# A change to a kernel

A Trainium2 kernel in raw Bass. Each change is traced through the code before it is run; then its result is given, and at the end why.

## The inputs

The reference program's inputs, by name, type and shape:

~~~text
x: float32 [4, 256, 128]
ctx_1024: float32 [4, 512, 128]
mask_Bx1xSxS2_ik1: int32 [4, 1, 256, 512]
mask_BxS2_bf1: bool [4, 512]
mask_Bx1xSxS2_bf0: bool [4, 1, 256, 512]
L0_attn_Wq: float32 [128, 128]
L0_attn_Wk: float32 [128, 128]
L0_attn_Wv: float32 [128, 128]
L0_attn_Wo: float32 [128, 128]
L0_attn_lambda_q1: float32 [8]
L0_attn_lambda_k1: float32 [8]
L0_attn_lambda_q2: float32 [8]
L0_attn_lambda_k2: float32 [8]
L0_xattn_W_fc: float32 [128, 128]
L0_xattn_b_fc: float32 [128]
L0_ffn_w_router: float32 [8, 128]
L0_ffn_W1: float32 [8, 512, 128]
L0_ffn_b1: float32 [8, 512]
L0_ffn_W2: float32 [8, 128, 512]
L0_ffn_b2: float32 [8, 128]
L0_ffn_Ws1: float32 [512, 128]
L0_ffn_bs1: float32 [512]
L0_ffn_Ws2: float32 [128, 512]
L0_ffn_bs2: float32 [128]
L1_attn_W_qkv: float32 [128, 384]
L1_attn_b_qkv: float32 [384]
L1_attn_W_out: float32 [128, 128]
L1_attn_b_out: float32 [128]
L1_attn_w_sur: float32 [128]
L1_attn_b_sur: float32 []
L1_attn_threshold: float32 []
L1_xattn_Wq: float32 [128, 128]
L1_xattn_bq: float32 [128]
L1_xattn_Wk: float32 [128, 128]
L1_xattn_bk: float32 [128]
L1_xattn_Wv: float32 [128, 128]
L1_xattn_bv: float32 [128]
L1_xattn_Wo: float32 [128, 128]
L1_xattn_bo: float32 [128]
L1_ffn_Wr: float32 [128, 8]
L1_ffn_Wg: float32 [8, 128, 256]
L1_ffn_Wu: float32 [8, 128, 256]
L1_ffn_Wd: float32 [8, 256, 128]
L1_ffn_Sg: float32 [128, 256]
L1_ffn_Su: float32 [128, 256]
L1_ffn_Sd: float32 [256, 128]
L2_attn_in_proj_weight: float32 [384, 128]
L2_attn_in_proj_bias: float32 [384]
L2_attn_gamma: float32 [1, 1, 384]
L2_attn_linear_alpha: float32 [1, 1, 128]
L2_attn_linear_gamma: float32 [1, 1, 128]
L2_attn_out_proj_weight: float32 [128, 128]
L2_attn_out_proj_bias: float32 [128]
L2_xattn_w_concat: float32 [128, 128]
L2_ffn_w_gate: float32 [352, 128]
L2_ffn_w_up: float32 [352, 128]
L2_ffn_w_down: float32 [128, 352]
L3_attn_queries: float32 [128, 128]
L3_xattn_wq_w: float32 [128, 128]
L3_xattn_wq_b: float32 [128]
L3_xattn_wk_w: float32 [128, 128]
L3_xattn_wk_b: float32 [128]
L3_xattn_wv_w: float32 [128, 128]
L3_xattn_wv_b: float32 [128]
L3_xattn_wo_w: float32 [128, 128]
L3_xattn_wo_b: float32 [128]
L3_xattn_ln_g: float32 [128]
L3_xattn_ln_b: float32 [128]
L3_ffn_router_w: float32 [8, 128]
L3_ffn_w1: float32 [8, 512, 128]
L3_ffn_b1: float32 [8, 512]
L3_ffn_w2: float32 [8, 128, 512]
L3_ffn_b2: float32 [8, 128]
~~~

## The kernel

This version passes the check below. Parts that the changes do not touch are left out, as marked.

~~~python
from collections import deque
from contextlib import ExitStack
import numpy as np
import concourse.bass as bass
from concourse import mybir
ALU = mybir.AluOpType
ACT = mybir.ActivationFunctionType
AX = mybir.AxisListType.X
F32 = mybir.dt.float32
BF16 = mybir.dt.bfloat16
I32 = mybir.dt.int32
U8 = mybir.dt.uint8
P = 128
B, S, S2, E = 4, 256, 512, 128
H, D = 16, 8
TPB = S // P
NT = B * TPB
NC = B * S2 // P
TOK = B * S
CTX = B * S2
PAIRS = H // 2
SLOT = 64
COLS = 32
GROUP = P // COLS
PARTS = [(0, 0), (1, 0), (2, 0), (0, 1), (1, 1), (0, 2)]
QUERY_RUNS = [(0, 3), (3, 2), (5, 1)]
ROW_MASK = len(PARTS) * D
ROW_MAX = ROW_MASK + 1
K_SCORE = ROW_MASK + 1
K_EXP = ROW_MAX + 3
BIG = float(2 ** 66)
LN_EPS = 1e-5
NE = 8
FH = 512
FJ = FH // P
F1 = 256
F1J = F1 // P
F2 = 352
F2J = (F2 + P - 1) // P
FP4_BLOCK = 16
VA = H * (D + 1)
WARM = 16
LEAD = 2
DV0 = 16
H0 = 8
LAMBDA_INIT = 0.8 - 0.6 * float(np.exp(-0.3))
MOE_SCALE = 1.0 / float(np.sqrt(1 + 2 / NE))
RSQRT8 = 1.0 / float(np.sqrt(8.0))
RSQRT128 = 1.0 / float(np.sqrt(128.0))
DK3 = float(np.float32(np.sqrt(np.float16(8.0)))) + 1e-8
def columns(parts):
    at, n = {}, 0
    for name, width in parts:
        at[name] = (n, width)
        n += width
    return at, n
KEEP_AT, KEEP_N = columns([
    ("ident", P), ("blockdiag", P), ("rev", NE),
    ("L0x_fcT", E), ("L0f_router", NE), ("L1a_qkv", 3 * E + 1), ("L1a_out", E),
    ("L1x_qT", E), ("L1x_kT", E), ("L1x_vT", E), ("L1x_oT", E), ("L1f_router", NE),
    ("L2a_inT", 3 * E), ("L2a_outT", E), ("L2x_T", E), ("L3a_q", E),
    ("L3x_qT", E), ("L3x_kvT", 2 * E), ("L3x_oT", E), ("L3f_router", NE),
    ("L0f_b1", NE * FJ), ("L0f_bs1", FJ), ("L3f_b1", NE * FJ),
    ("L1x_bq", 1), ("L1x_bk", 1), ("L3x_bq", 1),
])
L0A_AT, L0A_N = columns([("qT", E), ("qpT", E), ("kT", E), ("kpT", E), ("vT", E), ("oT", E),
                         ("qcos", S), ("qsin", S), ("kcos", S), ("ksin", S)])
ROW_AT, ROW_N = columns([
    ("L0x_b", E), ("L1a_bqkv", 3 * E + 1), ("L1a_bout", E), ("L1x_bv", E), ("L1x_bo", E),
    ("L2a_bin", 3 * E), ("L2a_gamma", 3 * E), ("L2a_alpha", E), ("L2a_bout", E), ("L2a_lgamma", E),
    ("L3x_bkv", 2 * E), ("L3x_bo", E), ("L3x_g", E), ("L3x_b", E),
    ("lq1", D), ("lk1", D), ("lq2", D), ("lk2", D), ("thr", 1),
])
FFN_N = 9 * FH + 9 * FJ * E
class Lane:
    def __init__(self, engine, sem):
        self.engine, self.sem, self.count, self.seen = engine, sem, 0, {}
    def mark(self, instruction):
        instruction.then_inc(self.sem, 1)
        self.count += 1
        return (self.sem, self.count)
    def wait(self, *marks):
        for sem, value in marks:
            if self.seen.get(id(sem), 0) < value:
                self.engine.wait_ge(sem, value)
                self.seen[id(sem)] = value
    def step(self, instruction):
        m = self.mark(instruction)
        self.wait(m)
        return m
class Transfers:
    def __init__(self, sem):
        self.sem, self.count = sem, 0
    def start(self, lane, dst, src):
        lane.engine.dma_start(dst, src).then_inc(self.sem, 16)
        self.count += 16
    def done(self):
        return (self.sem, self.count)
class Slot:
    def __init__(self, ap):
        self.ap, self.freed = ap, ()
class Ring:
    def __init__(self, slots):
        self.slots, self.n = slots, 0
    def held(self):
        return self.slots[self.n % len(self.slots)].freed is None
    def take(self, lane):
        slot = self.slots[self.n % len(self.slots)]
        self.n += 1
        lane.wait(*slot.freed)
        slot.freed = None
        return slot
def decoder(nc, d, out, stop_after="L3f"):
    with ExitStack() as ctx:
        build(nc, d, out, ctx, stop_after)
def build(nc, d, out, ctx, stop_after):
    def sb(name, shape, dt=F32):
        return ctx.enter_context(nc.sbuf_tensor(name, shape, dt))
    every_transfer = []
    def transfers(name):
        t = Transfers(ctx.enter_context(nc.semaphore("dma_" + name)))
        every_transfer.append(t)
        return t
    def lane(engine, name):
        return Lane(engine, ctx.enter_context(nc.semaphore(name)))
    pe, dve, act, pool, sp = nc.tensor, nc.vector, nc.scalar, nc.gpsimd, nc.sync
    PE, V, A, G, Q = (lane(pe, "pe_done"), lane(dve, "dve_done"), lane(act, "act_done"),
                      lane(pool, "pool_done"), lane(sp, "sp_done"))
# ... lines 129 to 131 left out
    qT = sb("qT", [P, TOK])
    q_stack = sb("q_stack", [P, B, PAIRS, S], BF16)
    self_stack = sb("self_stack", [P, PAIRS, TOK], BF16)
    ctx_stack = sb("ctx_stack", [P, PAIRS, CTX], BF16)
    parts = sb("parts", [P, 3, TOK], BF16)
    ffn_w = sb("ffn_w", [P, FFN_N])
# ... lines 138 to 142 left out
    kv3 = sb("kv3", [P, B, E])
    ident_b = sb("ident_b", [P, P], BF16)
    far_b = sb("far_b", [P, P], BF16)
    stats = sb("stats", [P, NT, 6])
    mv = sb("mv", [P, NT, 2])
    rstd = sb("rstd", [P, NT])
    mx = sb("mx", [P, B, 2, PAIRS, TPB])
    mparts = sb("mparts", [P, 3, 2 * TPB * PAIRS], BF16)
    mT = sb("mT", [96, B, P], BF16)
    rsum = sb("rsum", [P, 2, TPB, GROUP])
    gates = sb("gates", [P, NT, NE + 1])
    gatesT = parts[:].rearrange("p s t -> p (s t)").bitcast(F32)[0:NE + 1, 0:TOK]
    b2 = sb("b2", [NE + 1, 2, E])
    small = sb("small", [P, 4, 2 * TPB * PAIRS])
    lam = sb("lam", [P, 8])
    lam8 = sb("lam8", [P, 2, D])
# ... lines 159 to 166 left out
    def kp(name, lo=0, n=None):
        a, w = KEEP_AT[name]
        return keep[:, a + lo:a + lo + (w - lo if n is None else n)]
    def rw(name):
        a, w = ROW_AT[name]
        return rows[:, a:a + w]
    def l0w(name):
        a, w = L0A_AT[name]
        return ffn_w[:, a:a + w]
    def wk(lo, n):
        return work[:, lo:lo + n]
    outT = wk(12288 - 2 * S, 2 * S).rearrange("p (g t) -> p g t", g=2)
    ps_a = [ctx.enter_context(nc.psum_tensor(f"ps_a{i}", [P, 512], F32)) for i in range(2)]
    ps_t = [ctx.enter_context(nc.psum_tensor(f"ps_t{i}", [P, 2, 512], F32)) for i in range(2)]
    ps_v = ctx.enter_context(nc.psum_tensor("ps_v", [P, 512], F32))
    ps_m = ctx.enter_context(nc.psum_tensor("ps_m", [P, 2, S], F32))
    one = Ring([Slot(t[:]) for t in ps_a])
    two = Ring([Slot(t[:]) for t in ps_t])
    outs = Ring([Slot(ps_v[:, 0:S])])
    misc = Ring([Slot(ps_m[:, 0, :])])
    q_scr = nc.dram_tensor("q_scr", (H, 3, D, TOK), BF16)
    k_scr = nc.dram_tensor("k_scr", (H, 3, D, TOK), BF16)
    c_scr = nc.dram_tensor("c_scr", (H, 3, D, CTX), BF16)
    kx_scr = nc.dram_tensor("kx_scr", (H, 3, D, CTX), BF16)
    m_scr = nc.dram_tensor("m_scr", (2, NC, P), BF16)
    v_scr = nc.dram_tensor("v_scr", (2, P, NC * H * (D + 1)), F32)
# ... lines 193 to 197 left out
    t_ctx.start(Q, wk(0, 2048).rearrange("p (t f) -> p t f", t=NC), d["ctx_1024"].rearrange("b (j p) f -> p (b j) f", p=P))
    t_bf.start(Q, ident_b[:], d["const_bf16"][0])
    t_bf.start(Q, far_b[:], d["const_bf16"][1])
    t_rows.start(Q, rows[:], d["rows"][0:1, :].broadcast_to([P, ROW_N]))
# ... lines 202 to 205 left out
    G.mark(pool.memset(halves[:, 1:2], 0.5))
    q_set = G.mark(pool.memset(q_stack[:], 1.0))
    self_set = G.mark(pool.memset(self_stack[:], 1.0))
    va0_set = G.mark(pool.memset(ffn_w[:, L0A_N:L0A_N + NT * H0 * (DV0 + 1) + COLS], 1.0))
# ... lines 210 to 226 left out
    A.wait(lam_sum)
    lam_exp = A.mark(act.activation(lam[:, 2:4], lam[:, 0:2], ACT.Exp))
    V.wait(lam_exp)
    V.step(dve.tensor_tensor(lam[:, 4:5], lam[:, 3:4], lam[:, 2:3], ALU.subtract))
    V.step(dve.tensor_scalar(lam[:, 5:6], lam[:, 4:5], -LAMBDA_INIT, None, ALU.add))
    background = deque()
    def spawn(task):
        background.append(task)
        return task
    def tick():
        for task in list(background):
            if next(task, "end") == "end":
                background.remove(task)
    def claim(ring, lane_):
        while ring.held():
            yield
        return ring.take(lane_)
    def warm(n):
        slot = take(outs, PE)
        for _ in range(n):
            m = pe.matmul(ps_v[:], ident_b[:], far_b[:].unsqueeze(1).broadcast_to([P, 4, P]),
                          start=True, stop=True)
        slot.freed = (PE.mark(m),)
    def take(ring, lane_):
        while ring.held():
            tick()
        return ring.take(lane_)
    room_held = set()
    def hold(room):
        while room in room_held:
            yield
        room_held.add(room)
    release = room_held.remove
    def finish(task):
        while task in background:
            tick()
    def await_prologue(b):
        while b not in prologue_done:
            tick()
        finish(prologue_done.pop(b))
    def evacuate(turn, dst, src, ready):
        if turn % 2:
            A.wait(ready)
            return A.mark(act.copy(dst, src))
        V.wait(ready)
        return V.mark(dve.tensor_copy(dst, src))
    lifter = [A]
    def lift(dst, src, ready, scale=1.0):
        lifter[0].wait(*ready)
        if lifter[0] is A:
            return A.mark(act.activation(dst, src, ACT.Copy, scale=scale))
        return V.mark(dve.tensor_scalar(dst, src, scale, None, ALU.mult))
    def power(dst, src, exponent, ready):
        e = halves[:, 0:1] if exponent < 0 else halves[:, 1:2]
        G.wait(ready)
        return G.mark(pool.tensor_tensor(dst, src, e.broadcast_to(list(src.shape)), ALU.pow))
    def tiles(b):
        return range(b * TPB, (b + 1) * TPB)
    def cols(b):
        return slice(b * S, (b + 1) * S)
    xn_ready, xnT_ready, prologue_done = {}, {}, {}
    def statistics(src, b):
        for t in tiles(b):
            m = V.mark(dve.bn_stats(stats[:, t, :], src[:, t, :]))
        V.wait(m)
        for t in tiles(b):
            m = V.mark(dve.bn_aggr(mv[:, t, :], stats[:, t, :]))
        V.wait(m)
        r = rstd[:, b * TPB:(b + 1) * TPB]
        m = V.mark(dve.tensor_scalar(r, mv[:, b * TPB:(b + 1) * TPB, 1], LN_EPS, None, ALU.add))
        return power(r, r, -0.5, m)
    def normalised(src, b, rooted):
        V.wait(rooted)
        for t in tiles(b):
            m = V.mark(dve.tensor_scalar(xn[:, t, :], src[:, t, :], mv[:, t, 0:1], rstd[:, t:t + 1],
                                         ALU.subtract, ALU.mult))
        return m
    def norm(b, bias_row=None, turn=True, dst=None, scale=1.0):
# ... lines 305 to 308 left out
        bias_added[b] = ()
        if bias_row is not None:
            G.wait(m)
            for t in tiles(b):
                g = G.mark(pool.tensor_tensor(x[:, t, :], x[:, t, :], bias_row, ALU.add))
            bias_added[b] = (g,)
        if turn:
            yield
            yield from turn_batch(b, xn, xnT if dst is None else dst, m, scale)
    def turn_batch(b, src, dst, ready, scale=1.0):
        slot = yield from claim(misc, PE)
        PE.wait(ready)
        for i, t in enumerate(tiles(b)):
            m = PE.mark(pe.transpose(slot.ap[:, i * P:(i + 1) * P], src[:, t, :], ident))
        yield
        xnT_ready[b] = m = lift(dst[:, cols(b)], slot.ap, [m], scale)
        slot.freed = (m,)
    def project_batch(b, dst, w, bias, scale, ready):
        slot = yield from claim(misc, PE)
        PE.wait(ready)
        m = PE.mark(pe.matmul(slot.ap, w, xnT[:, cols(b)], start=True, stop=True))
        yield
        A.wait(m)
        m = A.mark(act.activation(dst[:, cols(b)], slot.ap, ACT.Identity, bias=bias, scale=scale))
        slot.freed = (m,)
        projected[b] = m
    bias_added, projected = {}, {}
    def split(src, dst, ready, dst_free=()):
        V.wait(*ready)
        V.wait(*dst_free)
        V.step(dve.tensor_copy(dst[:, 0, :], src))
        V.step(dve.tensor_tensor(src, src, dst[:, 0, :], ALU.subtract))
        V.step(dve.tensor_copy(dst[:, 1, :], src))
        V.step(dve.tensor_tensor(src, src, dst[:, 1, :], ALU.subtract))
        return V.mark(dve.tensor_copy(dst[:, 2, :], src))
    def write_parts(t, scr, src, lo, n, ready):
        Q.wait(ready)
        for s in range(3):
            t.start(Q, scr[:, s, :, lo:lo + n], src[:, s, :])
        return t.done()
    def fill_queries(t, b, written, free):
        Q.wait(written, *free)
        for parity in range(2):
            heads = q_scr[:, :, :, cols(b)].rearrange("(h two) s d t -> two (s d) h t", two=2)[parity]
            for block, n in QUERY_RUNS:
                p0 = parity * SLOT + block * D
                t.start(Q, q_stack[p0:p0 + n * D, b, :, :], heads[0:n * D])
        return t.done()
    def fill_keys(t, scr, stack, lo, n, written, free):
        Q.wait(written, *free)
        for parity in range(2):
            heads = scr[:, :, :, lo:lo + n].rearrange("(h two) s d t -> two (s d) h t", two=2)[parity]
            for block, (_, part) in enumerate(PARTS):
                p0 = parity * SLOT + block * D
                t.start(Q, stack[p0:p0 + D, :, lo:lo + n], heads[part * D:(part + 1) * D])
        return t.done()
    def fill_mask_row(t, stack, row):
        for parity in range(2):
            p0 = parity * SLOT + ROW_MASK
            n = stack.shape[-1]
            src = row.rearrange("t p -> (t p)")[0:n].rearrange("(o h n) -> o h n", o=1, h=1)
            t.start(Q, stack[p0:p0 + 1, :, :], src.broadcast_to([1, PAIRS, n]))
    state = {"q_free": [(q_set,)] * B, "self_free": (self_set,), "ctx_free": (), "parts_free": [()] * B,
             "x": [t_x.done()] * B, "vaug_free": (), "ffn_free": ()}
# ... lines 373 to 376 left out
    t_maxrow = [transfers(f"maxrow{b}") for b in range(B)]
    def queries(b, ready):
        m = split(qT[:, cols(b)], parts[:, :, cols(b)], ready, state["parts_free"][b])
        yield
        written = write_parts(t_write[b], q_scr, parts[:, :, cols(b)], b * S, S, m)
        state["parts_free"][b] = (written,)
        q_filled[b] = fill_queries(t_fill[b], b, written, state["q_free"][b])
    def self_keys(b, kT, ready):
        m = split(kT[:, cols(b)], parts[:, :, cols(b)], ready, state["parts_free"][b])
        yield
        written = write_parts(t_kwrite[b], k_scr, parts[:, :, cols(b)], b * S, S, m)
        state["parts_free"][b] = (written,)
        k_filled[b] = fill_keys(t_kfill[b], k_scr, self_stack, b * S, S, written, state["self_free"])
    q_filled, k_filled = {}, {}
    def head_slot(h):
        return h % 2 * SLOT, h // 2
    def max_to_stack(b, m, max_ready):
        col = mx[:, b, :, :, :].rearrange("p a h q -> p (a h q)")
        V.wait(m)
        V.step(dve.tensor_copy(mparts[:, 0, :], col))
        V.step(dve.tensor_tensor(col, col, mparts[:, 0, :], ALU.subtract))
        V.step(dve.tensor_copy(mparts[:, 1, :], col))
        V.step(dve.tensor_tensor(col, col, mparts[:, 1, :], ALU.subtract))
        m = V.mark(dve.tensor_copy(mparts[:, 2, :], col))
        yield
        slot = yield from claim(misc, PE)
        PE.wait(m)
        ps = slot.ap[0:96, 0:64].bitcast(BF16)
        m = PE.mark(pe.transpose(ps, mparts[:].rearrange("p s c -> p (s c)"), ident_b[:]))
        yield
        V.wait(m, t_maxrow[b].done())
        m = V.mark(dve.tensor_copy(mT[:, b, :], ps))
        slot.freed = (m,)
        Q.wait(m)
        for s in range(3):
            for parity in range(2):
                r = (s * 2 + parity) * TPB * PAIRS
                p0 = parity * SLOT + ROW_MAX + s
                t_maxrow[b].start(Q, q_stack[p0:p0 + 1, b, :, :].rearrange("o h (q t) -> o (h q) t", q=TPB),
                                  mT[r:r + TPB * PAIRS, b, :])
        max_ready[b] = t_maxrow[b].done()
    def turn_group(b, g, slot, ready, weigh, close, following):
        o = outT[:, g % 2, :]
        m = lift(o, slot.ap, [ready, *outT_free[g % 2]])
        slot.freed = (m,)
        yield
        slot = yield from claim(misc, PE)
        PE.wait(m)
        for q in range(TPB):
            m = PE.mark(pe.transpose(slot.ap[:, q * P:(q + 1) * P], o[:, q * P:(q + 1) * P], ident))
        outT_free[g % 2] = (m,)
        yield
        V.wait(m)
        m = weigh(b, g, slot.ap.rearrange("p (q j e) -> p q j e", q=TPB, e=COLS), rsum[:, g % 2, :, :])
        slot.freed = (m,)
        if g == H // GROUP - 1:
            yield
            yield from close(b, m)
            if following:
                prologue_done[b] = spawn(following(b))
    def attention(k_stack, nk, values, dv, k_ready, v_ready, weigh, close, following, add_mask=None,
                  pt_at=(4096, 7)):
        nkt = nk // P
        units = nkt // 2
        pts = Ring([Slot(wk(pt_at[0] + i * 1024, 1024).rearrange("p (a k q) -> p a k q", a=2, k=2))
                    for i in range(pt_at[1])])
        max_ready, held = {}, {}
        def maxima(step, part):
            b, pair = divmod(step, PAIRS)
            if pair == 0 and part == 0:
                await_prologue(b)
                if b == 0:
                    warm(WARM)
                PE.wait(q_filled[b], k_ready(b))
            slots = []
            for i in range(2 if nk == S2 else 1):
                slot = take(one, PE)
                parity = i if nk == S2 else part
                p0 = parity * SLOT
                for q in ([part] if nk == S2 else range(TPB)):
                    lo = 0 if nk == S2 else q * nk
                    m = PE.mark(pe.matmul(slot.ap[:, lo:lo + nk], q_stack[p0:p0 + K_SCORE, b, pair, q * P:(q + 1) * P],
                                          k_stack[p0:p0 + K_SCORE, pair, b * nk:(b + 1) * nk],
                                          start=True, stop=True))
                slots.append((slot, parity, m))
            for slot, parity, m in slots:
                V.wait(m)
                if add_mask:
                    m = V.mark(dve.tensor_tensor_reduce(
                        slot.ap, slot.ap, add_mask[0][:, b * TPB + part, :], 1.0, -3e38,
                        ALU.add, ALU.max, mx[:, b, parity, pair, part:part + 1]))
                elif nk == S2:
                    m = V.mark(dve.tensor_reduce(mx[:, b, parity, pair, part:part + 1], slot.ap,
                                                 AX, ALU.max, negate=True))
                else:
                    m = V.mark(dve.tensor_reduce(mx[:, b, parity, pair, :],
                                                 slot.ap.rearrange("p (i k) -> p i k", k=nk),
                                                 AX, ALU.max, negate=True))
                slot.freed = (m,)
            if pair == PAIRS - 1 and part == 1:
                if add_mask:
                    V.wait(m)
                    c = mx[:, b, :, :, :].rearrange("p a h q -> p (a h q)")
                    m = V.mark(dve.tensor_scalar(c, c, -1.0, None, ALU.mult))
                spawn(max_to_stack(b, m, max_ready))
        def exps(step, unit):
            b, pair = divmod(step, PAIRS)
            while b not in max_ready:
                tick()
            slot = take(two, PE)
            PE.wait(max_ready[b])
            for i in range(2):
                k = 2 * unit + i
                for parity in range(2):
                    p0 = parity * SLOT
                    m = pe.matmul(slot.ap[:, parity, i * S:(i + 1) * S],
                                  k_stack[p0:p0 + K_EXP, pair, b * nk + k * P:b * nk + (k + 1) * P],
                                  q_stack[p0:p0 + K_EXP, b, pair, :], start=True, stop=add_mask is None,
                                  skip_group_check=add_mask is not None)
                    if add_mask:
                        m = pe.matmul(slot.ap[:, parity, i * S:(i + 1) * S], ident_b[:], add_mask[1][:, b, k, :],
                                      start=False, stop=True, skip_group_check=True)
            m = PE.mark(m)
            if pair == PAIRS - 1 and unit == units - 1:
                state["q_free"][b] = (m,)
            pt = pts.take(A)
            A.wait(m)
            m = A.mark(act.activation(pt.ap.rearrange("p a k q -> p (a k q)"),
                                      slot.ap.rearrange("p a n -> p (a n)"), ACT.Exp))
            slot.freed = (m,)
            held[step, unit] = (pt, m)
        def sums(b, g):
            slot = take(outs, PE)
            for k in range(nkt):
                for j in range(GROUP):
                    pt, ready = held[b * PAIRS + 2 * g + j // 2, k // 2]
                    PE.wait(ready, v_ready(b))
                    m = pe.matmul(slot.ap[j * COLS:(j + 1) * COLS, :], values(b * nkt + k, g * GROUP + j),
                                  pt.ap[:, j % 2, k % 2, :], start=(k == 0), stop=(k == nkt - 1),
                                  tile_position=(0, j * COLS))
            m = PE.mark(m)
            for key in [key for key in held if key[0] // 2 == (b * PAIRS + 2 * g) // 2]:
                held.pop(key)[0].freed = (m,)
            spawn(turn_group(b, g, slot, m, weigh, close, following))
            return m
        n_steps = B * PAIRS
        ahead = PAIRS + LEAD
        for i in range(ahead):
            maxima(i, 0)
            maxima(i, 1)
            tick()
        for i in range(n_steps):
            if i == 0:
                warm(WARM)
            exps(i, 0)
            tick()
            if i + ahead < n_steps:
                maxima(i + ahead, 0)
            tick()
            if units == 2:
                exps(i, 1)
            if i and i % 2 == 0:
                sums((i - 1) // PAIRS, (i - 1) % PAIRS // 2)
            tick()
            if i + ahead < n_steps:
                maxima(i + ahead, 1)
            tick()
        last = sums(B - 1, H // GROUP - 1)
        return last
    outT_free = [(), ()]
    def normalise(b, g, heads, rs, scale=None):
        V.step(dve.reciprocal(rs, heads[:, :, :, D]))
        if scale is not None:
            V.step(dve.tensor_tensor(rs, rs, scale[:, b * TPB:(b + 1) * TPB].unsqueeze(2)
                                     .broadcast_to([P, TPB, GROUP]), ALU.mult))
        o = xn[:, b * TPB:(b + 1) * TPB, g * GROUP * D:(g + 1) * GROUP * D].rearrange("p q (j e) -> p q j e", e=D)
        return V.mark(dve.tensor_tensor(o, heads[:, :, :, 0:D],
                                        rs.unsqueeze(3).broadcast_to([P, TPB, GROUP, D]), ALU.mult))
    def project_out(b, w, ready, post=None):
        slot = yield from claim(misc, PE)
        PE.wait(ready)
        for i, t in enumerate(tiles(b)):
            m = PE.mark(pe.transpose(slot.ap[:, i * P:(i + 1) * P], xn[:, t, :], ident))
        yield
        m = lift(qT[:, cols(b)], slot.ap, [m])
        slot.freed = (m,)
        yield
        slot = yield from claim(misc, PE)
        PE.wait(m)
        for i, t in enumerate(tiles(b)):
            m = PE.mark(pe.matmul(slot.ap[:, i * P:(i + 1) * P], qT[:, t * P:(t + 1) * P], w, start=True, stop=True))
        yield
        V.wait(m, *bias_added[b])
        xb = x[:, b * TPB:(b + 1) * TPB, :]
        ps = slot.ap.rearrange("p (q f) -> p q f", q=TPB)
        if post is not None:
            V.step(dve.tensor_tensor(ps, ps, post.unsqueeze(1).broadcast_to([P, TPB, E]), ALU.mult))
        m = V.mark(dve.tensor_tensor(xb, ps, xb, ALU.add))
        slot.freed = (m,)
        state["x"][b] = m
    ctx_tok = wk(0, 2048).rearrange("p (t f) -> p t f", t=NC)
    ctxT = wk(2048, 2048)
    t_cwrite, t_kxwrite, t_vwrite, t_mrow = (transfers(n) for n in ("cwrite", "kxwrite", "vwrite", "mrow"))
    t_cfill, t_vload, t_mask, t_mask3 = (transfers(n) for n in ("cfill", "vload", "mask", "mask3"))
    t_w0, t_w1, t_w2, t_w3 = (transfers(f"w{i}") for i in range(4))
    def turn_context():
        PE.wait(t_ctx.done())
        V.wait(t_ctx.done())
        for g in range(4):
            slot = yield from claim(one, PE)
            for i in range(4):
                m = PE.mark(pe.transpose(slot.ap[:, i * P:(i + 1) * P], ctx_tok[:, 4 * g + i, :], ident))
            ctxT_ready.append(evacuate(g, ctxT[:, g * 512:(g + 1) * 512], slot.ap, m))
            slot.freed = (ctxT_ready[-1],)
# ... lines 591 to 600 left out
    def context_keys_l3():
        kv_free = ()
        for b in range(B):
            V.wait(*kv_free)
            for g in range(2):
                slot = yield from claim(one, PE)
                PE.wait(ctxT_ready[b])
                for i in range(2):
# ... lines 609 to 617 left out
            yield
            slot = yield from claim(one, PE)
            PE.wait(m)
            for i in range(4):
# ... lines 622 to 630 left out
    def context_values_l1():
        V.wait(t_rows.done())
        for g in range(4):
            slot = yield from claim(one, PE)
            PE.wait(ctxT_ready[g])
            for i in range(4):
# ... lines 637 to 652 left out
    def context_keys():
        kx = wk(4096, 2048)
        for g in range(4):
            slot = yield from claim(one, PE)
            PE.wait(ctxT_ready[g])
            m = PE.mark(pe.matmul(slot.ap, kp("L1x_kT"), ctxT[:, g * 512:(g + 1) * 512], start=True, stop=True))
            yield
            A.wait(m)
            m = A.mark(act.activation(kx[:, g * 512:(g + 1) * 512], slot.ap, ACT.Identity, bias=kp("L1x_bk")))
            slot.freed = (m,)
            kx_ready.append(m)
# ... lines 664 to 673 left out
    def prepare_mask():
        yield from ()
        m_room = (t_cwrite.done(), t_kxwrite.done(), t_vwrite.done(), (V.sem, V.count))
        for half in range(2):
# ... lines 678 to 687 left out
            for b in range(2 * half, 2 * half + 2):
                for k in range(S2 // P):
# ... lines 690 to 692 left out
                    for q in range(TPB):
                        mm = PE.mark(pe.transpose(ps[:, q * P:(q + 1) * P],
                                                  far_q[:, b * TPB + q, k * P:(k + 1) * P], ident_b[:]))
                    A.wait(mm)
                    mm = A.mark(act.copy(far_k[:, b, k, :], ps))
                    slot.freed = (mm,)
                    if k % 2:
# ... lines 700 to 706 left out
    ROOM_AT = L0A_N + NT * H0 * (DV0 + 1) + COLS
    kv = ffn_w[:, ROOM_AT:ROOM_AT + 8 * E].rearrange("p (t c) -> p t c", t=4)
    def prepare_context():
        yield from turn_context()
        yield from context_keys_l3()
        yield from context_values_l1()
        yield from context_keys()
        yield from prepare_mask()
    def load_ctx_stack(scr, mask, written):
        Q.wait(t_mrow.done())
        fill_keys(t_cfill, scr, ctx_stack, 0, CTX, written, state["ctx_free"] + (ctx_set,))
        fill_mask_row(t_cfill, ctx_stack, m_scr[mask])
    def load_values(which):
        Q.wait(t_vwrite.done(), vx_sent[-1], vx_sent[-2], *state["vaug_free"])
        t_vload.start(Q, vaug_pad[:, 0:NC * VA], v_scr[which])
    def finish_out():
        t_out = transfers("out")
        Q.wait(*state["x"], *(m for b in range(B) for m in bias_added[b]))
        t_out.start(Q, out.rearrange("b (j p) f -> p (b j) f", p=P), x[:])
        for t in every_transfer:
            Q.wait(t.done())
# ... lines 728 to 731 left out
    def l0a_prologue(b):
# ... lines 733 to 735 left out
        for dst, w, wp, c, s_, after in ((qT, "qT", "qpT", "qcos", "qsin", queries),
# ... lines 737 to 747 left out
            m = V.mark(dve.tensor_tensor(o, o, rope_tmp, ALU.add))
            if after is queries:
                yield from queries(b, [m])
            else:
                yield from self_keys(b, dst, [m])
            yield
        slot = yield from claim(misc, PE)
# ... lines 755 to 761 left out
        slot.freed = (m,)
        va_ready[b] = m
    va_ready = {}
    def l0a_weigh(b, g, heads, rs):
        V.step(dve.reciprocal(rs, heads[:, :, :, DV0]))
        r2 = rs.rearrange("p q (j two) -> p q j two", two=2)
        V.step(dve.tensor_scalar(r2[:, :, :, 1], r2[:, :, :, 1], lam[:, 5:6], None, ALU.mult))
        tmp = l0a_tmp[:, g % 2, :].rearrange("p (q j e) -> p q j e", q=TPB, e=DV0)
        V.step(dve.tensor_tensor(tmp, heads[:, :, :, 0:DV0], rs.unsqueeze(3).broadcast_to([P, TPB, GROUP, DV0]),
                                 ALU.mult))
        for q in range(TPB):
            two = tmp[:, q, :, :].rearrange("p (j two) e -> p j two e", two=2)
            o = xn[:, b * TPB + q, g * 2 * DV0:(g + 1) * 2 * DV0].rearrange("p (j e) -> p j e", e=DV0)
            m = V.mark(dve.tensor_tensor(o, two[:, :, 0, :], two[:, :, 1, :], ALU.add))
        return m
    def l0a_close(b, m):
# ... lines 778 to 791 left out
    l0a_tmp = wk(7912, 2 * TPB * GROUP * DV0).rearrange("p (g c) -> p g c", g=2)
    def cross_prologue(bias_row, scale, project=None):
        def prologue(b):
            row = None if bias_row is None else rw(bias_row)
            if project is None:
                yield from norm(b, row, dst=qT, scale=scale)
                m = xnT_ready[b]
            else:
                yield from norm(b, row)
                yield from project_batch(b, qT, kp(project), bq_scaled[:], scale, xnT_ready[b])
                m = projected[b]
            yield
            yield from queries(b, [m])
        return prologue
    def cross(w_out, v_ready, following, add_mask=None):
        values = lambda tile, h: vaug_pad[:, tile * VA + h * (D + 1):tile * VA + h * (D + 1) + COLS]
        if add_mask:
            PE.wait(state["mask_ready"])
            V.wait(state["mask_ready"])
        last = attention(ctx_stack, S2, values, D, lambda b: t_cfill.done(), lambda b: v_ready, normalise,
                         lambda b, m: project_out(b, w_out, m), following, add_mask)
        state["ctx_free"] = state["vaug_free"] = (last,)
    def ffn_prologue(b):
        yield from norm(b)
    def route(router, eps):
        for b in range(B):
            await_prologue(b)
        slot = take(one, PE)
        for b in range(B):
            PE.wait(xnT_ready[b])
# ... lines 822 to 835 left out
        slot.freed = (m,)
        A.wait(m)
        V.wait(A.mark(act.activation(p_, p_, ACT.Exp)))
        V.step(dve.tensor_reduce(r[1], p_, AX, ALU.add))
        V.step(dve.reciprocal(r[1], r[1]))
# ... lines 841 to 883 left out
    def down(parts_of, blocks, following=None):
        for b in range(B):
            for hidden, w2, scalar_of, ready in parts_of:
                slot = take(one, PE)
                PE.wait(ready)
                for i, t in enumerate(tiles(b)):
                    for j in range(blocks):
# ... lines 891 to 903 left out
    def experts(n, up, blocks, w2_of, scalar_of, following):
        each = lambda e, held: (held[0], lambda j: w2_of(e, j), lambda t: scalar_of(e, t), held[1])
        held = up(0)
        for e in range(n - 2):
            nxt = up(e + 1)
            down([each(e, held)], blocks)
            held = nxt
        nxt = up(n - 1)
        down([each(n - 2, held), each(n - 1, nxt)], blocks, following)
        state["ffn_free"] = held[0].freed + nxt[0].freed
# ... lines 914 to 931 left out
        def w2_of(e, j):
            return weights[:, w_off2 + (e * FJ + j) * E:w_off2 + (e * FJ + j + 1) * E]
        def scalar_of(e, t):
            return gates[:, t, e:e + 1] if e < NE else MOE_SCALE
        def first_up(e):
            if e == 1:
                add_gated_bias(bias_which, bias_rows, gated)
            return up(e)
# ... lines 940 to 965 left out
        def w2_of(e, j):
            return ffn_w[:, (18 * F1J + e * F1J + j) * P:(18 * F1J + e * F1J + j + 1) * P]
        experts(NE + 1, up, F1J, w2_of, lambda e, t: gates[:, t, e:e + 1] if e < NE else 1.0, following)
    QKV_N = 3 * E + 1
# ... lines 970 to 1026 left out
        for dst, off, after in ((qT, 0, queries), (kT, E, self_keys)):
# ... lines 1028 to 1054 left out
    def l1_attention(following):
        WIDE = S + P
        UH = 8
# ... lines 1058 to 1060 left out
        held = {}
# ... lines 1062 to 1160 left out
        def group_sums(u, c):
            b, half = divmod(u, 2)
            for n, g in enumerate(halves_of):
                slot = take(outs, PE)
                PE.wait(held[u, n], va_ready[b])
                for k in range(TPB):
                    for j in range(GROUP):
# ... lines 1168 to 1170 left out
                        m = pe.matmul(slot.ap[j * COLS:(j + 1) * COLS, q0:S], vaug_pad[:, at:at + COLS],
                                      c.ap[:, n * 4 + j, blk], start=(k == 0), stop=(k == 1),
                                      tile_position=(0, j * COLS), skip_group_check=True)
                m = PE.mark(m)
                spawn(turn_group(b, half * 2 + n, slot, m, lambda b, g, hd, rs: normalise(b, g, hd, rs, spike),
# ... lines 1176 to 1179 left out
        reduced = {u: nearest(u) for u in range(2)}
        unit = distances(0, reduced[0])
        for u in range(n_units):
            c = unit[0]
            weights(u, *unit)
            if u + 1 < n_units:
                unit = distances(u + 1, reduced[u + 1])
            if u + 2 < n_units:
                reduced[u + 2] = nearest(u + 2)
# ... lines 1189 to 1193 left out
    def l2a_prologue(b):
        yield from norm(b, rw("L2a_bout"))
        yield
        for t in tiles(b):
            slot = yield from claim(one, PE)
            PE.wait(xnT_ready[b])
            m = PE.mark(pe.matmul(slot.ap[:, 0:3 * E], xnT[:, t * P:(t + 1) * P], kp("L2a_inT"),
# ... lines 1201 to 1208 left out
    def l2_attention(following):
        for s in range(B):
# ... lines 1211 to 1223 left out
            A.wait(m)
            m = A.mark(act.activation(sc, sc, ACT.Exp, scale=RSQRT8))
            tick()
            V.wait(m)
# ... lines 1228 to 1243 left out
    def l2a_close(b, m, following):
        yield from project_out(b, kp("L2a_outT"), m, post=rw("L2a_lgamma"))
        prologue_done[b] = spawn(following(b))
    def fp4(src, n, ready, at):
        nb = n // FP4_BLOCK
        a, mag, sgn = (wk(at + i * n, n) for i in range(3))
        sc, rs = (wk(at + 3 * n + i * nb, nb) for i in range(2))
        blk = lambda t: t.rearrange("p (b e) -> p b e", e=FP4_BLOCK)
        wide = lambda t: t.unsqueeze(2).broadcast_to([P, nb, FP4_BLOCK])
        V.wait(*ready)
        V.step(dve.tensor_reduce(sc, blk(src), AX, ALU.max, apply_absolute_value=True))
        V.step(dve.tensor_scalar(sc, sc, 1.0 / 6.0, 1e-12, ALU.mult, ALU.max))
        V.step(dve.reciprocal(rs, sc))
        m = V.mark(dve.tensor_tensor(blk(mag), blk(src), wide(rs), ALU.mult))
        A.wait(m)
        m = A.mark(act.activation(sgn, mag, ACT.Sign, scale=0.5))
        A.wait(m)
        m = A.mark(act.activation(mag, mag, ACT.Abs))
        yield
        V.wait(m)
# ... lines 1264 to 1277 left out
    def l2f_weights():
        at = 4096
        yield from fp4(f2_raw, F2_N, [t_w2.done()], at)
        m = restored[at]
        for dst, off in ((gT, 0), (uT, F2J * P), (dT, 2 * F2J * P)):
            yield
            slot = yield from claim(one, PE)
            PE.wait(m)
            down_ = off == 2 * F2J * P
# ... lines 1287 to 1299 left out
    def l2f_at(b):
        return b % 2 * (4 * N2 + 96)
    def l2f_prologue(b):
        yield from norm(b, turn=False)
        flat = kT[:, cols(b)]
        at = l2f_at(b)
        yield from hold(at)
        yield from fp4(flat, S, [xn_ready[b], *l2f_free[b % 2]], at)
        release(at)
        yield from turn_batch(b, xn, xnT, restored[at])
    l2f_free = {0: (), 1: ()}
    def l2f_batch(b, following):
        PE.wait(state["w2_ready"])
        at = l2f_at(b)
        hbuf = wk(at + 3 * N2 + 96, N2)
        yield from hold(at)
        for i, t in enumerate(tiles(b)):
            slot = yield from claim(two, PE)
            PE.wait(xnT_ready[b])
            pe.matmul(slot.ap[:, 0, 0:F2], xnT[:, t * P:(t + 1) * P], gT[:, 0:F2], start=True, stop=True)
            m = PE.mark(pe.matmul(slot.ap[:, 1, 0:F2], xnT[:, t * P:(t + 1) * P], uT[:, 0:F2], start=True, stop=True))
            h = hbuf[:, i * F2:(i + 1) * F2]
            A.wait(m, *l2f_free[b % 2])
            m = A.mark(act.activation(h, slot.ap[:, 0, 0:F2], ACT.Silu))
            V.wait(m)
            m = V.mark(dve.tensor_tensor(h, h, slot.ap[:, 1, 0:F2], ALU.mult))
# ... lines 1326 to 1330 left out
        for i, t in enumerate(tiles(b)):
            slot = yield from claim(one, PE)
            PE.wait(m)
            for j in range(F2J):
# ... lines 1335 to 1339 left out
            A.wait(mm, *state["vaug_free"])
            A.mark(act.copy(hT[:, 0:2 * P], slot.ap[:, 0:2 * P]))
            mm = A.mark(act.copy(hT[0:F2 - 2 * P, 2 * P:3 * P], slot.ap[0:F2 - 2 * P, 2 * P:3 * P]))
            slot.freed = (mm,)
            yield
            slot = yield from claim(one, PE)
            PE.wait(mm)
            for j in range(F2J):
# ... lines 1348 to 1357 left out
    def per_batch(stage, following):
        for b in range(B):
            await_prologue(b)
            task = spawn(stage(b, following))
            tick()
    def l3a_batch(b):
        yield from norm(b)
        slot = yield from claim(misc, PE)
# ... lines 1366 to 1370 left out
        slot.freed = (m,)
        yield
        slot = yield from claim(misc, PE)
# ... lines 1374 to 1377 left out
        slot.freed = (m,)
        yield
        slot = yield from claim(misc, PE)
# ... lines 1381 to 1387 left out
        slot.freed = (m,)
# ... lines 1389 to 1393 left out
    def l3x_penalty():
        raw = self_stack[:].rearrange("p h t -> p (h t)").bitcast(I32)[:, 0:NT * S2 // 4] \
            .rearrange("p (t k) -> p t k", t=NT)
        V.wait(t_mask3.done())
        V.step(dve.tensor_reduce(cm[:], raw, AX, ALU.max))
        V.step(dve.tensor_scalar(cm[:], cm[:], 3e38, 3e38, ALU.mult, ALU.mult))
    def l3x_batch(b):
# ... lines 1401 to 1406 left out
        PE.wait(state["kv3"], projected[b])
        slot = yield from claim(misc, PE)
        m = PE.mark(pe.matmul(slot.ap, kv3[:, b, :], qT[:, cols(b)], start=True, stop=True))
        yield
        A.wait(m)
        m = A.mark(act.copy(xnT[:, cols(b)], slot.ap))
        slot.freed = (m,)
        slot = yield from claim(misc, PE)
        PE.wait(m)
        for i, t in enumerate(tiles(b)):
            m = PE.mark(pe.matmul(slot.ap[:, i * P:(i + 1) * P], xnT[:, t * P:(t + 1) * P], kp("L3x_oT"),
                                  start=True, stop=True))
        V.wait(m, m_res)
        xs = xn[:, b * TPB:(b + 1) * TPB, :]
        m = V.mark(dve.tensor_tensor(xs, slot.ap.rearrange("p (t f) -> p t f", t=TPB), xs, ALU.add))
        slot.freed = (m,)
        V.wait(m)
        m = statistics(xn, b)
        yield
        V.wait(normalised(xn, b, m))
        wide = lambda n: rw(n).unsqueeze(1).broadcast_to([P, TPB, E])
        V.step(dve.tensor_tensor(xs, xs, wide("L3x_g"), ALU.mult))
        V.step(dve.tensor_tensor(xs, xs, wide("L3x_b"), ALU.add))
        xb = x[:, b * TPB:(b + 1) * TPB, :]
        state["x"][b] = V.mark(dve.tensor_tensor(xb, xb, xs, ALU.add))
        yield
        yield from norm(b)
    def b1_of(name, e, j):
        return kp(name, e * FJ + j, 1) if e < NE else kp("L0f_bs1", j, 1)
    def run():
        Q.wait(m_mask)
        t_mrow.start(Q, m_scr[0], d["const_bf16"][2, 0:NC, :])
        t_mrow.start(Q, m_scr[1], maskrow[:])
        Q.wait(self_set, t_mrow.done())
        fill_mask_row(t_mrow, self_stack, m_scr[0])
        PE.wait(t_mrow.done())
        G.wait(t_rows.done())
        G.mark(pool.tensor_tensor(rw("L2a_bout"), rw("L2a_bout"), rw("L2a_lgamma"), ALU.mult))
        G.wait((G.sem, G.count))
        for b in range(B):
            prologue_done[b] = spawn(l0a_prologue(b))
        prep = spawn(prepare_context())
        last = attention(self_stack, S,
                         lambda tile, h: va0[:, tile * 136 + h // 2 * 17:tile * 136 + h // 2 * 17 + COLS], DV0,
                         lambda b: k_filled[b], lambda b: va_ready[b], l0a_weigh, l0a_close,
                         cross_prologue("L0x_b", RSQRT128), pt_at=(8192, 3))
        state["self_free"] = (last,)
        finish(prep)
        if stop("L0a"):
            return
        load_ctx_stack(c_scr, 0, t_cwrite.done())
        Q.wait(t_kxwrite.done())
        cross(kp("L0x_fcT"), state["va0"], ffn_prologue, add_mask=(far_q, far_k))
        if stop("L0x"):
            return
        Q.wait(*state["ctx_free"])
        t_w0.start(Q, ffn_w[:, 0:FFN_N], d["L0f_w"][:, :])
        load_ctx_stack(kx_scr, 1, t_kxwrite.done())
        gelu_experts(kp("L0f_router"), None, NE + 1, 9 * FH, lambda e, j: b1_of("L0f_b1", e, j), t_w0, 0,
                     NE + 1, ffn_w, l1a_prologue)
        if stop("L0f"):
            return
        Q.wait(*state["ffn_free"])
        t_w1.start(Q, ffn_w[:, 0:F2_AT], d["L1f_w"][:, :])
        t_w2.start(Q, f2_raw, d["L2f_w"][:, :])
        lifter[0] = V
        l1_attention(cross_prologue("L1x_bo", RSQRT8, project="L1x_qT"))
        lifter[0] = A
        if stop("L1a"):
            return
        load_values(1)
        cross(kp("L1x_oT"), t_vload.done(), ffn_prologue)
        if stop("L1x"):
            return
        load_ctx_stack(c_scr, 0, t_cwrite.done())
        load_values(0)
        Q.wait(*state["self_free"])
        t_mask3.start(Q, self_stack[:].rearrange("p h t -> p (h t)").bitcast(I32)[:, 0:NT * S2 // 4]
                      .rearrange("p (t k) -> p t k", t=NT), d["mask_L3"].rearrange("b o (j p) k -> p (b o j) k", p=P))
        spawn(l2f_weights())
        swiglu_experts(t_w1, l2a_prologue)
        if stop("L1f"):
            return
        l2_attention(cross_prologue(None, RSQRT8))
        if stop("L2a"):
            return
        cross(kp("L2x_T"), t_vload.done(), l2f_prologue)
        if stop("L2x"):
            return
        w3 = ctx_stack[:].rearrange("p h t -> p (h t)").bitcast(F32)
        Q.wait(*state["ctx_free"])
# ... lines 1498 to 1501 left out
    def stop(name):
        if stop_after == name:
            while background:
                tick()
        return stop_after == name
    run()
    finish_out()
def shape_constants():
# ... lines 1510 to 1524 left out
    tables = [np.tile(t.T.astype(np.float32), (H, 1)) for t in tables]
    return ident, blockdiag, far, rev, tables
def lay_out(inp):
    g = lambda n: np.asarray(inp[n])
    ident, blockdiag, far, rev, tables = shape_constants()
    def fill(at, n, parts):
        out = np.zeros((P, n), np.float32)
        assert set(parts) == set(at)
        for name, a in parts.items():
            lo, w = at[name]
            assert a.shape == (P, w), (name, a.shape, w)
            out[:, lo:lo + w] = a
        return out
# ... lines 1538 to 1557 left out
    r = {
        "L0x_b": g("L0_xattn_b_fc"), "L1a_bqkv": np.concatenate([g("L1_attn_b_qkv"), g("L1_attn_b_sur")[None]]),
        "L1a_bout": g("L1_attn_b_out"), "L1x_bv": g("L1_xattn_bv"), "L1x_bo": g("L1_xattn_bo"),
        "L2a_bin": g("L2_attn_in_proj_bias"), "L2a_gamma": g("L2_attn_gamma")[0, 0],
# ... lines 1562 to 1572 left out
    def up(w):
        return w.transpose(2, 0, 1).reshape(E, -1)
    def dn(w):
        e, dd, f = w.shape
        return w.transpose(0, 2, 1).reshape(e, f // P, P, dd).transpose(2, 0, 1, 3).reshape(P, -1)
    def pad(w):
        a = np.zeros((F2J * P, E), np.float32)
        a[:F2] = w
        return a.reshape(F2J, P, E).transpose(1, 0, 2).reshape(P, -1)
# ... lines 1582 to 1596 left out
STOP_AFTER = "L3f"
def kernel(**inputs):
    import concourse.bacc as bacc
    from concourse.bass_utils import run_bass_kernel_spmd
    nc = bacc.Bacc("TRN2", target_bir_lowering=False, num_devices=1)
    arrays = lay_out(inputs)
    d = {n: nc.dram_tensor("in_" + n, a.shape, mybir.dt.from_np(a.dtype), kind="ExternalInput").ap()
         for n, a in arrays.items()}
    out = nc.dram_tensor("out_x", (B, S, E), F32, kind="ExternalOutput").ap()
    decoder(nc, d, out, STOP_AFTER)
    r = run_bass_kernel_spmd(nc, [{"in_" + n: a for n, a in arrays.items()}], core_ids=[0])
    return r.results[0]["out_x"]
~~~

## The check

Each version is built for the chip and then run in the instruction-level simulator with its race detector on. The run must end, and the outputs must be finite and agree with the reference within bounds. A version can fail by a data race, a semaphore race, a deadlock, NaN or inf, wrong values, a read of memory that it has not written, or a refusal by the build. The simulator fills memory that was never written with NaN and refuses most reads of bytes that still belong to an earlier tile.

## Change 1, to the kernel above

~~~diff
--- before.py
+++ after.py
@@ -435,11 +435,15 @@
             if following:
                 prologue_done[b] = spawn(following(b))
     def attention(k_stack, nk, values, dv, k_ready, v_ready, weigh, close, following, add_mask=None,
-                  pt_at=(4096, 7)):
+                  pt_at=(4096, 14)):
         nkt = nk // P
-        units = nkt // 2
-        pts = Ring([Slot(wk(pt_at[0] + i * 1024, 1024).rearrange("p (a k q) -> p a k q", a=2, k=2))
-                    for i in range(pt_at[1])])
+        pts = Ring([Slot(wk(pt_at[0] + i * 512, 512)) for i in range(pt_at[1])])
+        banks = [[Slot(t[:, j, :]) for j in range(2)] for t in ps_t]
+        for pair_, whole in zip(banks, two.slots):
+            for slot in pair_:
+                slot.freed = whole.freed
+        max_banks = Ring(one.slots + [banks[0][0]])
+        exp_banks = Ring([banks[0][1], *banks[1]])
         max_ready, held = {}, {}
         def maxima(step, part):
             b, pair = divmod(step, PAIRS)
@@ -450,7 +454,7 @@
                 PE.wait(q_filled[b], k_ready(b))
             slots = []
             for i in range(2 if nk == S2 else 1):
-                slot = take(one, PE)
+                slot = take(max_banks, PE)
                 parity = i if nk == S2 else part
                 p0 = parity * SLOT
                 for q in ([part] if nk == S2 else range(TPB)):
@@ -479,40 +483,37 @@
                     c = mx[:, b, :, :, :].rearrange("p a h q -> p (a h q)")
                     m = V.mark(dve.tensor_scalar(c, c, -1.0, None, ALU.mult))
                 spawn(max_to_stack(b, m, max_ready))
-        def exps(step, unit):
+        def exps(step, k):
             b, pair = divmod(step, PAIRS)
             while b not in max_ready:
                 tick()
-            slot = take(two, PE)
+            slot = take(exp_banks, PE)
             PE.wait(max_ready[b])
-            for i in range(2):
-                k = 2 * unit + i
-                for parity in range(2):
-                    p0 = parity * SLOT
-                    m = pe.matmul(slot.ap[:, parity, i * S:(i + 1) * S],
-                                  k_stack[p0:p0 + K_EXP, pair, b * nk + k * P:b * nk + (k + 1) * P],
-                                  q_stack[p0:p0 + K_EXP, b, pair, :], start=True, stop=add_mask is None,
-                                  skip_group_check=add_mask is not None)
-                    if add_mask:
-                        m = pe.matmul(slot.ap[:, parity, i * S:(i + 1) * S], ident_b[:], add_mask[1][:, b, k, :],
-                                      start=False, stop=True, skip_group_check=True)
+            for parity in range(2):
+                p0 = parity * SLOT
+                o = slot.ap[:, parity * S:(parity + 1) * S]
+                m = pe.matmul(o, k_stack[p0:p0 + K_EXP, pair, b * nk + k * P:b * nk + (k + 1) * P],
+                              q_stack[p0:p0 + K_EXP, b, pair, :], start=True, stop=add_mask is None,
+                              skip_group_check=add_mask is not None)
+                if add_mask:
+                    m = pe.matmul(o, ident_b[:], add_mask[1][:, b, k, :],
+                                  start=False, stop=True, skip_group_check=True)
             m = PE.mark(m)
-            if pair == PAIRS - 1 and unit == units - 1:
+            if pair == PAIRS - 1 and k == nkt - 1:
                 state["q_free"][b] = (m,)
             pt = pts.take(A)
             A.wait(m)
-            m = A.mark(act.activation(pt.ap.rearrange("p a k q -> p (a k q)"),
-                                      slot.ap.rearrange("p a n -> p (a n)"), ACT.Exp))
+            m = A.mark(act.activation(pt.ap, slot.ap, ACT.Exp))
             slot.freed = (m,)
-            held[step, unit] = (pt, m)
+            held[step, k] = (pt, m)
         def sums(b, g):
             slot = take(outs, PE)
             for k in range(nkt):
                 for j in range(GROUP):
-                    pt, ready = held[b * PAIRS + 2 * g + j // 2, k // 2]
+                    pt, ready = held[b * PAIRS + 2 * g + j // 2, k]
                     PE.wait(ready, v_ready(b))
                     m = pe.matmul(slot.ap[j * COLS:(j + 1) * COLS, :], values(b * nkt + k, g * GROUP + j),
-                                  pt.ap[:, j % 2, k % 2, :], start=(k == 0), stop=(k == nkt - 1),
+                                  pt.ap[:, j % 2 * S:(j % 2 + 1) * S], start=(k == 0), stop=(k == nkt - 1),
                                   tile_position=(0, j * COLS))
             m = PE.mark(m)
             for key in [key for key in held if key[0] // 2 == (b * PAIRS + 2 * g) // 2]:
@@ -528,13 +529,14 @@
         for i in range(n_steps):
             if i == 0:
                 warm(WARM)
-            exps(i, 0)
+            for k in range(nkt // 2):
+                exps(i, k)
             tick()
             if i + ahead < n_steps:
                 maxima(i + ahead, 0)
             tick()
-            if units == 2:
-                exps(i, 1)
+            for k in range(nkt // 2, nkt):
+                exps(i, k)
             if i and i % 2 == 0:
                 sums((i - 1) // PAIRS, (i - 1) % PAIRS // 2)
             tick()
@@ -542,6 +544,8 @@
                 maxima(i + ahead, 1)
             tick()
         last = sums(B - 1, H // GROUP - 1)
+        for pair_, whole in zip(banks, two.slots):
+            whole.freed = pair_[0].freed + pair_[1].freed
         return last
     outT_free = [(), ()]
     def normalise(b, g, heads, rs, scale=None):
@@ -1449,7 +1453,7 @@
         last = attention(self_stack, S,
                          lambda tile, h: va0[:, tile * 136 + h // 2 * 17:tile * 136 + h // 2 * 17 + COLS], DV0,
                          lambda b: k_filled[b], lambda b: va_ready[b], l0a_weigh, l0a_close,
-                         cross_prologue("L0x_b", RSQRT128), pt_at=(8192, 3))
+                         cross_prologue("L0x_b", RSQRT128), pt_at=(8192, 6))
         state["self_free"] = (last,)
         finish(prep)
         if stop("L0a"):
~~~

### Trace

1. The diff, in order.
 - `attention` signature: the default becomes `pt_at=(4096, 14)`.
 - `pts`: slots shrink from 1024 to 512 columns of `work`; `units` goes.
 - `banks`: one `Slot` per 2 KiB bank of `ps_t0` and `ps_t1`, each taking its `freed` from `two.slots`.
 - `max_banks`: the two `ps_a` slots plus `ps_t0` bank 0. `exp_banks`: the other three `ps_t` banks.
 - `maxima`: takes from `max_banks`.
 - `exps`: works on one key tile `k`, with both parities in one bank; the activation covers 512 columns.
 - `sums`: looks up `held[..., k]` and slices `j % 2 * S`.
 - Main loop: `nkt // 2` calls of `exps` in each half.
 - End: `whole.freed` is rebuilt from its two banks.
 - L0a call: `pt_at=(8192, 6)`.

2. `work` ranges. L0a: 8192 + 6·512 = 11264, equal to the old 8192 + 3·1024. Cross: 4096 + 14·512 = 11264, equal to the old 4096 + 7·1024. `outT` starts at 12288 − 512 = 11776, and `l0a_tmp` ends at 7912 + 256 = 8168. No range grows, so this closes.

3. `pts` depth. `pts.take(A)` has no held loop, so taking a slot with `freed` None would fail in `lane.wait(*None)`.
 - L0a, nkt = 2: steps 0, 1 and 2 take slots 0 to 5, then `sums` at i = 2 frees 0 to 3. Step 3 takes 0 and 1. Step 4 takes 2 and 3, then `sums` frees 4, 5, 0 and 1. Step 5 takes 4 and 5.
 - Cross, nkt = 4: steps 0 to 2 take 0 to 11, then 0 to 7 are freed. Step 3 takes 12, 13, 0 and 1. Step 4 takes 2 to 5, which makes 12 held, and `sums` frees eight. The last call covers steps 30 and 31.
 Each reuse finds `freed = (m,)`, which the Activation lane waits on. Closed.

4. Contents of a probability slot. Bank columns are `parity * S` to `(parity + 1) * S`, and the activation copies all 512 in the same order. `sums` reads `j % 2 * S` with `k` in the key. Head parity equals `j % 2`, and the step is `b * PAIRS + 2 * g + j // 2`. The operand is [128, 256] against an output of 32 partitions by 256. Values are placed correctly.

5. Aliased slot objects. `max_banks` holds the same `Slot` objects as `one`, but its own counter. Can a background task in `claim(one, PE)` and `maxima` get one bank together? Both test and set the same `freed`; a None makes the other tick or yield, and a non-None carries the last reader's mark. For nk = 512, `maxima` may hold one bank while ticking for a second. In the printed part of `turn_context` and `context_keys`, a holder frees its bank without claiming another, so ticking releases it. Closed for the printed tasks.

6. `banks` against `two`. During `attention` a background `claim(two, PE)` would not see the new slots. The printed prologues (`queries`, `project_batch`, `turn_batch`) claim `misc`, the printed context tasks claim `one`, and `l2f_batch` claims `two` but is spawned after L2x. The claim lines of `prepare_mask` and parts of `l0a_prologue` are left out and are not judged. At the end every bank's `freed` is a tuple, because `maxima` and `exps` set it before returning, so the concatenation keeps both readers' marks.

7. Accumulate bits in the shared bank. With `add_mask`, the order is parity 0 main (`start=True`), parity 0 mask (`start=False`), parity 1 main (`start=True`), parity 1 mask. Does parity 1's start wipe parity 0's sum? By the Trainium skill's PSUM page it clears bits over the bank, not data, and parity 0 has no later accumulation. The matmuls write in issue order, so the values survive.

8. Row tiles of the two parities. `ROW_MASK` = 6·8 = 48, `ROW_MAX` = 49, `K_EXP` = 52. Parity 0 reads partitions 0 to 51 of both stacks; parity 1, with `p0 = SLOT` = 64, reads 64 to 115. The first lies in array row groups 0 and 1, the second in 2 and 3. They are disjoint row tiles, and the TensorE page states that matmuls at distinct row groups run concurrently, a few ns apart.

9. Where those two write. Removed: `slot.ap[:, parity, i * S:(i + 1) * S]`, so parity 0 wrote bank 0 and parity 1 bank 1 of a `ps_t`. For i = 1 each returned to its own bank with its own row tile; no bank saw two row tiles within a unit. Added: `o = slot.ap[:, parity * S:(parity + 1) * S]` with `slot.ap = t[:, j, :]`. In L0a the first trip, `exps(0, 0)`, takes `banks[0][1]`, that is `ps_t0` bank 1. Parity 0 writes bytes 0 to 1023 of that bank on all 128 partitions, and parity 1 writes bytes 1024 to 2047 of it.

10. Is there anything between the two writes? In L0a `add_mask` is None, so the loop body is a single `pe.matmul`. Only the last one is marked, by `m = PE.mark(m)` after the loop. No `PE.wait` on parity 0 stands before parity 1. Does queue order suffice? The Trainium skill's PSUM page says different row tiles may not access one bank at the same time, that software must keep them apart, and that two such writes to one bank × quadrant raise the collision error at four or more columns. Here there are 256 columns in all four quadrants. Disjoint columns do not help, since the conflict goes by bank and quadrant. The suspicion stands.

11. Other trips. A middle one, `exps(10, 1)` in L0a, has n = 21 and takes `exp_banks` slot 0 again; the pair repeats the pattern. The last, `exps(31, 1)`, does too. L1x and L2x also pass no `add_mask` and repeat it with nkt = 4. In L0x a K = 128 mask matmul stands between the parities and shares rows with both.

12. `maxima` for comparison. For nk = 512 each parity takes its own slot; for nk = 256 one slot holds one parity (`parity = part`) with both `q` on the same row tile. Reusing a slot waits on the Vector reduction, itself after the earlier matmul. Three maxima banks keep that separation, so no fault arises there.

13. Cross-engine use of the banks. An exp bank is read by the Activation engine and freed with its mark, and `take` makes PE wait for it. The Vector reads of `ps_t0` bank 0 and Activation reads of bank 1 are in different banks. Operands stay legal: one output is 256 fp32 columns within a bank.

14. Weighing. Layout, ring depths and handover of `freed` close. What remains is steps 8 to 10: on the first L0a exponent unit, two row tiles write one PSUM bank with no semaphore between them, on every schedule. That is a bank conflict, met well before any later layer. The values themselves would be right if it went unchecked, which is the remaining way to pass. The forecast is an unordered PSUM bank access.

Verdict before the run: it fails with a data race (chance of passing: 17 in 100).

### Result

The version failed with a data race.

~~~text
PsumBankConflict: PSUM bank conflict (core 0): PE WRITE(ps_t0) and the earlier PE WRITE(ps_t0) both use PSUM bank 3, partitions 0-31, and nothing orders them: the earlier instruction is PE instruction #154 and engine PE is only synchronized with PE instructions through #133. PSUM collision: two Tensor Engine matmuls from different row tiles (stationary operands at SBUF partitions 0 and 64, tiling mode 64x128) write the same PSUM bank quadrant (partitions 0-127 and 0-127) without ordering. The PE array runs different row tiles of one tiling mode concurrently; on trn2 this is NRT error 1004 (PSUM_COLLISION) at 4 or more fp32 columns per matmul and silently wrong sums at 1-2 columns.
Prior Instruction I-693 :  PE Matmult wait:S[dma_maxrow0]>=96 out=[dt.float32@ps_t0_set+512:[[1024, 128], [1, 256]]] in=[dt.bfloat16@q_stack_set:[[8192, 52], [1, 256]], dt.bfloat16@self_stack_set:[[8192, 52], [1, 128]]] start_tensor_calc=True stop_tensor_calc=True tile_size=(64, 128) tile_position=(0, 0) 
Current Instruction I-694 :  PE Matmult out=[dt.float32@ps_t0_set+768:[[1024, 128], [1, 256]]] in=[dt.bfloat16@q_stack_set+524288:[[8192, 52], [1, 256]], dt.bfloat16@self_stack_set+524288:[[8192, 52], [1, 128]]] start_tensor_calc=True stop_tensor_calc=True tile_size=(64, 128) tile_position=(64, 0)  update:S[pe_done]++1
~~~

## Trying a fix

Steps 8 to 10 hold: I-693 and I-694 are the parity 0 and 1 matmuls of one L0a unit, at `ps_t0` offsets 512 and 768, tile positions (0, 0) and (64, 0). A completion wait between parities supplies the missing order in all four layers.

~~~diff
--- before.py
+++ after.py
@@ -493,4 +493,6 @@
                 p0 = parity * SLOT
                 o = slot.ap[:, parity * S:(parity + 1) * S]
+                if parity:
+                    PE.step(m)
                 m = pe.matmul(o, k_stack[p0:p0 + K_EXP, pair, b * nk + k * P:b * nk + (k + 1) * P],
                               q_stack[p0:p0 + K_EXP, b, pair, :], start=True, stop=add_mask is None,
~~~

`PE.step(m)` marks parity 0's last matmul, the mask matmul where there is one, and holds parity 1 until it is done. Parity 1 is marked separately after the loop, so no instruction is marked twice, and the wait looks only backwards, so it cannot deadlock. `pe_done` gains 448 increments. The main risk is a left-out task, such as `prepare_mask`, claiming `two` during attention, which this race could have hidden. The trace's other steps favour a pass. Chance of passing: 84 in 100.

The patched version passed the check.

The pass confirms that the missing order was the fault, and that no second fault shows in the check; the patched version was not run on a chip. The patch cures it and keeps the one-bank units and the split of three banks each. It gives up the overlap of the two parities inside a unit. Giving each bank one parity and two key tiles is another place to mend. The forecast's worry about a left-out claim of `two` was a guess, and the check showed no fault from one.

## Why change 1 failed

The rule is in both the message and the Trainium skill's page on PSUM: different row tiles must not write one bank × quadrant at once, and keeping them apart is left to software. Before the change, the index `parity` in `slot.ap[:, parity, i * S:(i + 1) * S]` gave each row tile its own bank within a unit. A chip would be harmed: the page gives error 1004 for such writes at four or more fp32 columns, and here each has 256.

The trace in hindsight. One side remark is false: step 6 lists `queries` among the tasks that claim `misc`, but its printed body claims no bank. The verdict does not rest on it. Steps 8 to 10 decided the case and hold.

The recounts hold: 11264 columns as the end of the ring, 52 rows, and 21 takes before `exps(10, 1)`, with 21 mod 3 = 0.

Step 14's "The values themselves would be right if it went unchecked" is a guess that was not run. Steps 5 and 6 rest partly on left-out claim lines. The patched version's pass shows no fault from them, but does not print those lines. The failing run stopped before the later trips of step 11; the patched version ran them only with the wait in place.

To carry over. When a change repacks PSUM outputs so that matmuls from operands at different start partitions share a bank × quadrant, check whether they are different row tiles. If they are, in one tiling mode, and nothing orders them, give each its own bank or order them with a wait or an explicit drain, since disjoint columns do not separate them.
